# A change to a kernel

A Trainium2 kernel in raw Bass. Each change is traced through the code before it is run; then its result is given, and at the end why.

## The inputs

The reference program's inputs, by name, type and shape:

~~~text
L0_attn_x: float32 [16, 512, 128]
L0_attn_qkv_w: float32 [384, 128]
L0_attn_out_w: float32 [128, 128]
L0_attn_hex_w: float32 [6, 128]
L0_attn_hamming_lambda_logit: float32 []
L0_attn_q6_w: float32 [6, 128]
L0_attn_transforms: float32 [7, 6, 6]
L0_attn_transform_weights: float32 [16, 7]
L0_attn_scale_logit: float32 []
L0_attn_sips_alpha: float32 [1]
L0_attn_sips_beta: float32 [1]
L0_ffn_Wr: float32 [8, 128]
L0_ffn_br: float32 [8]
L0_ffn_W1: float32 [8, 512, 128]
L0_ffn_b1: float32 [8, 512]
L0_ffn_W2: float32 [8, 128, 512]
L0_ffn_b2: float32 [8, 128]
~~~

## The kernel

This version passes the check below. Parts that the changes do not touch are left out, as marked.

~~~python
from contextlib import ExitStack
import concourse.bass as bass
from concourse import mybir
F32 = mybir.dt.float32
BF16 = mybir.dt.bfloat16
I32 = mybir.dt.int32
U32 = mybir.dt.uint32
ALU = mybir.AluOpType
ACT = mybir.ActivationFunctionType
AX = mybir.AxisListType.X
P = 128
B, T, D = 16, 512, 128
H, HD = 16, 8
NT, NE6 = 7, 6
E, F = 8, 512
TT = T // P
NTOK = B * TT
FC = F // P
NSLOT = 72
# ... lines 20 to 23 left out
CH = 2 * T
# ... lines 25 to 45 left out
def build(nc, a, out):
    x_d = a["L0_attn_x"]
    with ExitStack() as ctx:
        def sb(name, shape, dt=F32):
            return ctx.enter_context(nc.sbuf_tensor(name, shape, dt))
        def sem(name):
            return ctx.enter_context(nc.semaphore(name))
        w1_d = nc.dram_tensor("w1_transposed_b1", [E, P, F + FC], F32, kind="Internal").ap()
        w2_d = nc.dram_tensor("w2_transposed_b2", [E, P, F + D], F32, kind="Internal").ap()
        mx_d = nc.dram_tensor("shift_parts", [2, NSHIFT, H * T], BF16, kind="Internal").ap()
        xt_d = nc.dram_tensor("xn_transposed", [B, P, T], F32, kind="Internal").ap()
        xs_d = nc.dram_tensor("x_sorted", [NSLOT * P, D], F32, kind="Internal").ap()
        ys_d = nc.dram_tensor("y_sorted", [NSLOT * P, D], F32, kind="Internal").ap()
        m_d = nc.dram_tensor("mix", [H, NE6 * NE6], F32, kind="Internal").ap()
# ... lines 60 to 64 left out
        z = sb("z", [P, NTOK, D])
        wqkvT = sb("wqkvT", [P, 3 * D])
        woT = sb("woT", [P, D])
# ... lines 68 to 70 left out
        posu = sb("posu", [P, NTOK], U32)
        etile = sb("etile", [P, NSLOT], I32)
        flag = sb("flag", [1, 1], I32)
        mean = sb("mean", [P, NTOK])
        rstd = sb("rstd", [P, NTOK])
        S = sb("S", [P, 2, NC, CH])
        QS = [sb(f"QS{i}", [ROWS, H, T], BF16) for i in range(2)]
        LK = [sb(f"LK{i}", [ROWS, T], BF16) for i in range(2)]
        V1 = [sb(f"V1_{i}", [P, TT, H, HP]) for i in range(2)]
        ps = [ctx.enter_context(nc.psum_tensor(f"bank{i}", [P, T], F32)) for i in range(1)]
        raw = [ctx.enter_context(nc.psum_tensor(f"raw{i}", [P, CH], F32)) for i in range(2)]
        lin = [ctx.enter_context(nc.psum_tensor(f"lin{i}", [P, T], F32)) for i in range(2)]
        pv = ctx.enter_context(nc.psum_tensor("pv", [P, T], F32))
# ... lines 84 to 93 left out
def setup(nc, a, out, g):
    ident, z, wqkvT, woT, hexT, mixS, par = (g[k] for k in ("ident", "z", "wqkvT", "woT", "hexT", "mixS", "par"))
    posu, etile, flag, mean, rstd, S, V1 = (g[k] for k in ("posu", "etile", "flag", "mean", "rstd", "S", "V1"))
    QS, LK, raw, lin, pv, misc = (g[k] for k in ("QS", "LK", "raw", "lin", "pv", "misc"))
    w1_d, w2_d, xt_d, xs_d, m_d, x_d = (g[k] for k in ("w1_d", "w2_d", "xt_d", "xs_d", "m_d", "x_d"))
    SX = 9 * P * 2
    NCLEAR = NSLOT * D // SX
    with ExitStack() as ctx:
        def sb(name, shape, dt=F32):
            return ctx.enter_context(nc.sbuf_tensor(name, shape, dt))
        def sem(name):
            return ctx.enter_context(nc.semaphore(name))
        small_in, x_in, w_in, b1_in = sem("small_in"), [sem(f"x_in{i}") for i in range(4)], sem("w_in"), sem("b1_in")
        const_ok, cleared, zeros_ok = sem("const_ok"), sem("cleared"), sem("zeros_ok")
        pe_small, small_out, act_chain, dve_chain, pool_chain = sem("pe_small"), sem("small_out"), sem("act_chain"), sem("dve_chain"), sem("pool_chain")
        b1_ok, b1_out, b2_out = sem("b1_ok"), sem("b1_out"), sem("b2_out")
        var_ok, root_ok, xn_ok, xnT_full, xnT_ok, lg_full, lg_out, xt_out = (sem(n) for n in (
            "var_ok", "root_ok", "xn_ok", "xnT_full", "xnT_ok", "lg_full", "lg_out", "xt_out"))
        oh_ok, rank_full, stats_ok = sem("oh_ok"), sem("rank_full"), sem("stats_ok")
        mix_exp_in, mix_exp, sig_in, sig_exp, mix_sb, mix_out, mix_in, ones_in = (sem(n) for n in (
            "mix_exp_in", "mix_exp", "sig_in", "sig_exp", "mix_sb", "mix_out", "mix_in", "ones_in"))
        wqkv = sb("wqkv", [P, 3, D])
        wo = sb("wo", [P, D])
        hx = sb("hx", [64, D])
        wr = sb("wr", [E, D])
        wrT = sb("wrT", [P, E])
        brr = sb("brr", [P, E])
        b1 = sb("b1", [E * FC, P])
        b1T = sb("b1T", [P, E * FC])
        b2r = sb("b2r", [P, E, D])
# ... lines 124 to 129 left out
        stats = sb("stats", [P, NTOK, 6])
        tA, tB, tC, tD = (sb(n, [P, NTOK]) for n in ("tA", "tB", "tC", "tD"))
        xn = [sb(f"xn{i}", [P, TT, D]) for i in range(2)]
        xT = [sb(f"xT{i}", [P, T]) for i in range(2)]
        lg = sb("lg", [P, NTOK, E])
        eq = sb("eq", [P, NTOK, E])
        ohf = sb("ohf", [P, NTOK, E])
        ohb = sb("ohb", [P, NTOK, E], BF16)
        scan = [sb(f"scan{i}", [P, NTOK, E]) for i in range(2)]
        cmp = sb("cmp", [P, NSLOT, E])
        sm = sb("sm", [P, 8, E])
        desc = sb("desc", [P, E])
        j128 = sb("j128", [P, NTOK])
        slotid = sb("slotid", [P, NSLOT])
        tri = sb("tri", [P, P], BF16)
        onesb = sb("onesb", [P, P], BF16)
        onesrow = sb("onesrow", [NSHIFT, T], BF16)
        zeros = S[:, 0].rearrange("p c n -> p (c n)")[:, 0:SX]
        NSMALL = 12
        block = ctx.enter_context(nc.Block())
# ... lines 150 to 166 stand in the diff
                for i in range(2):
                    sp.wait_ge(xnT_ok, bp * 2 + i + 2)
                    sp.dma_start(xt_d[bass.ds(bp * 2 + i, 1)].rearrange("b p n -> p (b n)"), xT[i][:]).then_inc(xt_out, 16)
            sp.wait_ge(mix_in, 16)
            sp.wait_ge(xt_out, 16 * B + 1)
            sp.wait_ge(b1_out, 16)
            sp.wait_ge(b2_out, 16)
        @block.scalar
        def _(act):
            act.sem_inc(xnT_ok, 1)
            for k, (dst, src) in enumerate((
                (par[:, 0:1], a["L0_attn_sips_alpha"].rearrange("(a n) -> a n", a=1).to_broadcast([P, 1])),
                (plog[:, 0:1], a["L0_attn_sips_beta"].rearrange("(a n) -> a n", a=1).to_broadcast([P, 1])),
                (plog[:, 1:2], bass.AP(a["L0_attn_hamming_lambda_logit"].tensor, 0, [[0, P], [1, 1]])),
                (plog[:, 2:3], bass.AP(a["L0_attn_scale_logit"].tensor, 0, [[0, P], [1, 1]])),
                (brr[:], a["L0_ffn_br"].rearrange("(a n) -> a n", a=1).to_broadcast([P, E])),
                (b2r[:], bass.AP(a["L0_ffn_b2"].tensor, 0, [[0, P], [D, E], [1, D]])),
                (tw[:], a["L0_attn_transform_weights"]),
                (tr[:], a["L0_attn_transforms"].rearrange("t d e -> t (d e)")),
# ... lines 186 to 193 stand in the diff
            nc.scalar.activation(st16[:, 0:NT], tw[:], ACT.Exp, bias=st16[:, 7:8], scale=2.0).then_inc(mix_exp, 1)
            nc.scalar.activation(plog[:, 4:6], plog[:, 1:3], ACT.Exp, scale=-1.0).then_inc(sig_exp, 1)
            act.wait_ge(mix_sb, 1)
            act.dma_start(g["m_d"], mix[:]).then_inc(mix_out, 16)
            act.wait_ge(mix_out, 16)
            act.dma_start(mixS[HEX0:HEX0 + NE6, 0:H * NE6].rearrange("d (e h) -> d e h", h=H),
# ... lines 200 to 213 stand in the diff
        def _(pool):
            link = Link(pool, pool_chain)
            link(nc.gpsimd.memset(hx[:], 0.0))
            link(nc.gpsimd.memset(zeros, 0.0))
            for i in range(2):
                link(nc.gpsimd.memset(LK[i][:], 0.0))
            nc.gpsimd.memset(onesrow[:], 1.0).then_inc(zeros_ok, 1)
            link(nc.gpsimd.memset(ident[:], 0.0))
            link(nc.gpsimd.affine_select(out=ident[:], in_=ident[:], compare_op=ALU.not_equal, fill=1.0, base=0,
                                         pattern=[[-1, P]], channel_multiplier=1))
            link(nc.gpsimd.memset(onesb[:], 1.0))
            link(nc.gpsimd.affine_select(out=tri[:], in_=onesb[:], compare_op=ALU.is_gt, fill=0.0, base=0,
                                         pattern=[[1, P]], channel_multiplier=-1))
            link(nc.gpsimd.iota(j128[:], pattern=[[P, NTOK]], base=0, channel_multiplier=0, allow_small_or_imprecise_dtypes=True))
# ... lines 228 to 235 left out
        def _(pe):
            pe.sem_inc(xnT_full, 1)
            pe.sem_inc(lg_full, 1)
            pe.wait_ge(const_ok, 1)
            pe.wait_ge(w_in, 96)
            for c in range(3):
                m = nc.tensor.transpose(misc[:, c * D:(c + 1) * D], wqkv[:, c, :], ident[:])
            m.then_inc(pe_small, 1)
            m = nc.tensor.transpose(pv[:, 0:D], wo[:], ident[:])
            m = nc.tensor.transpose(pv[:, D:D + 64], hx[:], ident[0:64, 0:64])
            m = nc.tensor.transpose(pv[:, 192:192 + E], wr[:], ident[0:E, 0:E])
            nc.tensor.transpose(pv[:, 256:256 + E * FC], b1[:], ident[0:E * FC, 0:E * FC]).then_inc(pe_small, 1)
            pe.wait_ge(mix_exp, 2)
            pe.wait_ge(small_out, 3)
            nc.tensor.transpose(misc[0:NT, 0:H], st16[:, 0:NT], ident[0:H, 0:H]).then_inc(pe_small, 1)
            pe.wait_ge(small_out, 4)
            nc.tensor.matmul(misc[0:H, 64:64 + NE6 * NE6], twT[:], tr[:], start=True, stop=True).then_inc(pe_small, 1)
            pe.wait_ge(small_out, 5)
            nc.tensor.matmul(misc[0:1, 128:128 + H], st16[:, 0:1], ident[0:H, 0:H], start=True, stop=True).then_inc(pe_small, 1)
            with pe.Fori(0, B // 2) as bp:
                for i in range(2):
                    pe.wait_ge(xn_ok, bp * 2 + i + 1)
                    pe.wait_ge(xnT_ok, bp * 2 + 1)
# ... lines 259 to 268 stand in the diff
            oh = ohb[:].rearrange("p t e -> p (t e)")
            nc.tensor.matmul(misc[:, 0:T], tri[:], oh, start=True, stop=True).then_inc(rank_full, 1)
            nc.tensor.matmul(lin[0][:, 0:T], onesb[:], oh, start=True, stop=True).then_inc(rank_full, 1)
        @block.vector
# ... lines 273 to 279 stand in the diff
                          misc[:, 0:D].rearrange("p (h d) -> p d h", h=H))
            v.tensor_copy(wqkvT[:, 0:2 * D].rearrange("p (c d h) -> p c d h", c=2, h=H)[:, 1],
                          misc[:, D:2 * D].rearrange("p (h d) -> p d h", h=H))
            v.tensor_copy(wqkvT[:, 2 * D:3 * D], misc[:, 2 * D:3 * D]).then_inc(small_out, 1)
            dve.wait_ge(pe_small, 2)
            dve.wait_ge(w_in, 96)
            v.tensor_copy(woT[:], pv[:, 0:D]).then_inc(small_out, 1)
            v.tensor_copy(hexT[:], pv[:, D:D + 64])
            v.tensor_copy(wrT[:], pv[:, 192:192 + E]).then_inc(small_out, 1)
            v.tensor_copy(b1T[:], pv[:, 256:256 + E * FC]).then_inc(b1_ok, 1)
            dve.wait_ge(small_in, 16 * 8)
            link(v.reduce_max(st16[:, 7:8], tw[:], AX))
            v.tensor_scalar(st16[:, 7:8], st16[:, 7:8], -2.0, None, ALU.mult).then_inc(mix_exp_in, 1)
            dve.wait_ge(mix_exp, 1)
            link(v.reduce_sum(st16[:, 7:8], st16[:, 0:NT], AX))
            link(v.reciprocal(st16[:, 7:8], st16[:, 7:8]))
            v.tensor_scalar(st16[:, 0:NT], st16[:, 0:NT], st16[:, 7:8], None, ALU.mult).then_inc(mix_exp, 1)
            dve.wait_ge(sig_exp, 1)
            link(v.tensor_scalar(plog[:, 4:6], plog[:, 4:6], 1.0, None, ALU.add))
            link(v.reciprocal(par[:, 2:4], plog[:, 4:6]))
            link(v.reciprocal(par[:, 1:2], plog[:, 0:1]))
            link(v.tensor_scalar(par[:, 4:5], par[:, 2:3], 0.5, None, ALU.mult))
            link(v.tensor_scalar(par[:, 5:6], par[:, 3:4], 2.0 / 6.0, None, ALU.mult))
            link(v.tensor_scalar(mixS[0:NE6, HAM0:HAM0 + NE6], ident[0:NE6, 0:NE6], par[0:NE6, 4:5], None, ALU.mult))
            link(v.tensor_copy(mixS[HEX0:HEX0 + NE6, HAM0 + NE6:HAM0 + 2 * NE6], ident[HEX0:HEX0 + NE6, HEX0:HEX0 + NE6]))
            link(v.tensor_copy(mixS[0:NE6, HAM0 + 2 * NE6:NA], ident[0:NE6, 0:NE6]))
            dve.wait_ge(pe_small, 3)
            v.tensor_copy(twT[:], misc[0:NT, 0:H]).then_inc(small_out, 1)
            dve.wait_ge(pe_small, 4)
            v.tensor_scalar(mix[:], misc[0:H, 64:64 + NE6 * NE6], par[0:H, 5:6], None, ALU.mult).then_inc(mix_sb, 1)
            dve.wait_ge(mix_sb, 1)
            v.tensor_reduce(st16[:, 0:1], mix[:], AX, ALU.add, apply_absolute_value=True).then_inc(small_out, 1)
            dve.wait_ge(pe_small, 5)
            link(v.reduce_max(plog[0:1, 6:7], misc[0:1, 128:128 + H], AX))
            link(v.scalar_tensor_tensor(out=plog[0:1, 6:7], in0=par[0:1, 2:3], scalar=3.0, in1=plog[0:1, 6:7],
                                        op0=ALU.mult, op1=ALU.add))
            link(v.tensor_scalar(plog[0:1, 7:8], par[0:1, 0:1], -1.0, None, ALU.mult))
# ... lines 317 to 365 stand in the diff
            link(v.tensor_reduce(tA[:], eq[:], AX, ALU.max))
            link(v.tensor_tensor(ohf[:], eq[:], over_t(tA[:]), ALU.is_equal))
            v.tensor_copy(ohb[:], ohf[:]).then_inc(oh_ok, 1)
            dve.wait_ge(rank_full, 2)
            tot = lin[0][:, 0:T].rearrange("p (t e) -> p t e", e=E)
            link(v.tensor_copy(scan[0][:], tot))
            cur, k = 0, 1
            while k < NTOK:
                link(v.tensor_copy(scan[1 - cur][:, 0:k, :], scan[cur][:, 0:k, :]))
                link(v.tensor_tensor(scan[1 - cur][:, k:, :], scan[cur][:, k:, :], scan[cur][:, 0:NTOK - k, :], ALU.add))
                cur, k = 1 - cur, 2 * k
            incl, other = scan[cur], scan[1 - cur]
            link(v.tensor_copy(sm[:, 0, :], incl[:, NTOK - 1, :]))
            link(v.tensor_tensor(eq[:], over_e(sm[:, 0, :]), over_t(j128[:]), ALU.is_gt))
            link(v.tensor_reduce(sm[:, 1, :], eq[:].rearrange("p t e -> p e t"), AX, ALU.add))
            src, k = 1, 1
            while k < E:
                link(v.tensor_copy(sm[:, src + 1, 0:k], sm[:, src, 0:k]))
                link(v.tensor_tensor(sm[:, src + 1, k:], sm[:, src, k:], sm[:, src, 0:E - k], ALU.add))
                src, k = src + 1, 2 * k
            link(v.tensor_tensor(sm[:, 5, :], sm[:, src, :], sm[:, 1, :], ALU.subtract))
            link(v.tensor_scalar(sm[:, 6, :], sm[:, 5, :], float(P), None, ALU.mult))
            link(v.tensor_tensor(incl[:], incl[:], tot, ALU.subtract))
            link(v.tensor_tensor(other[:], misc[:, 0:T].rearrange("p (t e) -> p t e", e=E), incl[:], ALU.add))
            link(v.tensor_tensor(other[:], other[:], over_e(sm[:, 6, :]), ALU.add))
            link(v.tensor_tensor(other[:], other[:], ohf[:], ALU.mult))
            link(v.tensor_reduce(tA[:], other[:], AX, ALU.add))
            link(v.tensor_copy(posu[:], tA[:]))
            link(v.tensor_tensor(cmp[:], slotid[:].rearrange("p (t a) -> p t a", a=1).to_broadcast([P, NSLOT, E]),
                                 sm[:, src, :].rearrange("p (a e) -> p a e", a=1).to_broadcast([P, NSLOT, E]), ALU.is_ge))
            link(v.tensor_reduce(slotid[:], cmp[:], AX, ALU.add))
# ... lines 397 to 406 stand in the diff
    "ffn": sorted(ATTN_JOBS + MERGE_JOBS + F_JOBS),
    "plain": sorted(ATTN_JOBS + MERGE_JOBS),
    "last": sorted(MERGE_JOBS),
}
NU = 2 * NC
MAXIMA_AT = (NQ - 2, 6)
PV_AT = {2: [0], 4: [1, 3], 6: [2]}
SCATTERS = [4, 8, 10, 10]
RELUS = [(1, 0, "A"), (1, 1, "A"), (1, 2, "A"), (2, 0, "B"), (2, 1, "B"), (3, 2, "B")]
GATHERS = [[0, 3, 7, 7], [7, 7, 7, 7]]
F_FROM, F_TO = 2, 14
assert (F_TO - F_FROM) * 2 * FG == NSLOT
N_RAW_IN, N_LIN_IN = 9, 18
def turn(b, kind, job):
    names = [j[2] for j in KINDS[kind]]
    n = len(PROLOGUE) + names.index(job)
    if kind == "first":
        return n
    n += len(KINDS["first"])
    if kind == "second":
        return n
    n += len(KINDS["second"])
    if kind == "ffn":
        return (b - F_FROM) * len(KINDS["ffn"]) + n
    n += len(KINDS["ffn"]) * (F_TO - F_FROM)
    if kind == "plain":
        return n
    return n + len(KINDS["plain"])
TAIL_TURN = turn(B - 1, "last", KINDS["last"][-1][2]) + 1
def each_batch(eng, body):
    body(0, 0, "first")
    body(1, 1, "second")
    with eng.Fori(0, (F_TO - F_FROM) // 2) as bp:
        body(bp * 2 + F_FROM, 0, "ffn")
        body(bp * 2 + F_FROM + 1, 1, "ffn")
    body(B - 2, 0, "plain")
    body(B - 1, 1, "last")
def following(b, pb, q):
    return (b, pb, q + 1) if q + 1 < NQ else (b + 1, 1 - pb, 0)
def layer(nc, a, out, g):
    z, wqkvT, woT, hexT, mixS, par, ident, S = (g[k] for k in ("z", "wqkvT", "woT", "hexT", "mixS", "par", "ident", "S"))
    QS, LK, V1, raw, lin, pv, misc = (g[k] for k in ("QS", "LK", "V1", "raw", "lin", "pv", "misc"))
    xt_d, qp_d, kp_d, ap_d, hp_d = (g[k] for k in ("xt_d", "qp_d", "kp_d", "ap_d", "hp_d"))
    w1_d, w2_d, xs_d, ys_d = (g[k] for k in ("w1_d", "w2_d", "xs_d", "ys_d"))
    etile, posu, mean, rstd = (g[k] for k in ("etile", "posu", "mean", "rstd"))
    with ExitStack() as ctx:
        def sb(name, shape, dt=F32):
            return ctx.enter_context(nc.sbuf_tensor(name, shape, dt))
        def sem(name):
            return ctx.enter_context(nc.semaphore(name))
# ... lines 457 to 463 left out
        at = sb("at", [P, TT, D])
        rec = sb("rec", [P, TT, QH])
        w1 = [sb(f"w1_{i}", [P, F + FC]) for i in range(FG)]
        w2 = [sb(f"w2_{i}", [P, F + D]) for i in range(FG)]
        one = sb("one", [P, 1])
        xin = sb("xin", [P, FG, D])
        xsT = sb("xsT", [P, FG, P])
        hid = [sb(f"hid{i}", [P, FC, P]) for i in range(FG)]
        ysb = sb("ysb", [P, FG, D])
# ... lines 473 to 490 left out
        def turns_before_maxima(b, kind):
            return turn(b, kind, KINDS[kind][0][2]) + len([j for j in KINDS[kind] if j[:2] < MAXIMA_AT])
        def jobs_at(kind, s, u):
            return [j[2] for j in KINDS[kind] if j[:2] == (s, u)]
# ... lines 495 to 498 left out
        mx = sb("mx", [P, H * TT])
        mrest = tmax[0:H * TT, 0:P]
        mparts = sb("mparts", [H * TT, NSHIFT, P], BF16)
# ... lines 502 to 504 left out
        NPX = 2 * H * TT + 1
        HT = H * TT
# ... lines 507 to 510 left out
        def _(pe):
            mm = nc.tensor.matmul
            pe.sem_inc(raw_full, 1)
            pe.sem_inc(lin_full, 1)
            pe.sem_inc(pv_done, 1)
            def fill_raw(bf, pf, q, c):
                n = (bf * NQ + q) * NC + c
                if not (isinstance(n, int) and n < 2):
# ... lines 519 to 522 left out
                for cc, col, j, kt, qs in PARTS:
                    if cc == c:
                        h = q * QH + j
                        m = mm(raw[(q + c) % 2][:, col:col + T - qs], RK[pf][:, h, kt * P:(kt + 1) * P],
                               QS[pf][:, h, qs:T], start=True, stop=True)
                m.then_inc(raw_full, 1)
            def fill_lin(bf, pf, q, u):
                c, half = u // 2, u % 2
                n = (bf * NQ + q) * NU + u
                if not (isinstance(n, int) and n < 2):
                    pe.wait_ge(s_done, n - 1)
                for cc, col, j, kt, qs in PARTS:
                    if cc == c and col // T == half:
                        h = q * QH + j
                        m = mm(lin[half][:, col - half * T:col - half * T + T - qs], LK[pf][:, kt * P:(kt + 1) * P],
                               QS[pf][:, h, qs:T], start=True, stop=True)
                m.then_inc(lin_full, 1)
            def weigh(pb, q, kts):
                for kt in kts:
                    for cc, col, j, k, qs in PARTS:
                        if k == kt:
                            m = mm(pv[j * HP:(j + 1) * HP, qs:T], V1[pb][:, kt, q * QH + j, :],
                                   S[:, q % 2, cc, col:col + T - qs], start=(kt == 0), stop=(kt == 2))
                return m
            def turn_tiles(src, n=TT):
# ... lines 548 to 550 left out
            def job(name, n, b, pb):
                if not (isinstance(n, int) and n == 0):
                    pe.wait_ge(misc_used, n)
                bn, pn = b + 1, 1 - pb
                k = (b - F_FROM) * 2 + (1 if name[-1] == "B" else 0)
                if name == "q":
                    pe.wait_ge(xt_in[pn], (bn - pn) * 8 + 16)
                    m = mm(misc[:], wqkvT[:, 0:D], xTr[pn][:], start=True, stop=True)
                elif name == "k":
                    m = mm(misc[:], wqkvT[:, D:2 * D], xTr[pn][:], start=True, stop=True)
                elif name == "codes":
                    m = mm(misc[0:64], hexT[:], xTr[pn][:], start=True, stop=True)
                elif name == "mixed":
                    m = mm(misc[:], mixS[:], ht[:], start=True, stop=True)
                elif name == "v":
                    for t in range(TT):
                        m = mm(misc[:, t * P:(t + 1) * P], xTr[pn][:, t * P:(t + 1) * P], wqkvT[:, 2 * D:3 * D],
# ... lines 568 to 571 left out
                elif name == "proj":
                    for t in range(TT):
# ... lines 574 to 594 left out
            def turn_outputs(b, s):
                pe.wait_ge(oT_ok, b * NQ + s + 1)
                for t in range(TT):
                    m = nc.tensor.transpose(pv[:, t * P:(t + 1) * P], oT[:, t * P:(t + 1) * P], ident[:])
                m.then_inc(o_full, 1)
            def maxima(bn, pn, n):
# ... lines 601 to 603 left out
                pe.sem_inc(waited_pe, 1)
                with pe.Fori(0, H) as h:
                    for qt in range(TT):
                        w, t = (qt + 1) * P, bn * NPX + (h * TT + qt) * 2
                        query = QS[pn][0:SHIFT0, bass.ds(h, 1), qt * P:w].rearrange("r h n -> r (h n)")
                        pe.wait_ge(px_used, t + 1)
                        mm(misc[:, 0:w], query, RK[pn][0:SHIFT0, bass.ds(h, 1), 0:w].rearrange("r h n -> r (h n)"),
# ... lines 611 to 615 left out
                pe.sem_inc(waited_pe, 1)
# ... lines 617 to 630 left out
            def body(b, pb, kind):
                for s in range(NQ):
                    bf, pf, qf = following(b, pb, s)
                    last_front = kind == "last" and s == NQ - 2
                    front = not (kind == "last" and s == NQ - 1)
                    for u in range(NU):
                        c = u // 2
                        if front:
# ... lines 639 to 642 left out
                            if u % 2 == 0:
                                if c + 2 < NC:
                                    fill_raw(bf, pf, qf, c + 2)
                                elif not last_front:
                                    if (s, u) == MAXIMA_AT:
                                        with general(pe):
                                            maxima(b + 1, 1 - pb, turns_before_maxima(b, kind))
                                    fill_raw(*following(bf, pf, qf), c + 2 - NC)
                        if u in PV_AT:
# ... lines 652 to 656 left out
                            m = weigh(pb, s, PV_AT[u])
                            if u == 6:
                                m.then_inc(pv_done, 1)
                        for name in jobs_at(kind, s, u):
                            job(name, turn(b, kind, name), b, pb)
# ... lines 662 to 664 left out
            job("merge", TAIL_TURN, B, 0)
            job("proj", TAIL_TURN + 1, B, 0)
        @block.scalar
        def _(act):
            def tanh(bf, q, c):
                n = (bf * NQ + q) * NC + c
                act.wait_ge(raw_full, n + 2)
                if c == 0 and not (isinstance(n, int) and n == 0):
                    act.wait_ge(pv_done, bf * NQ + q)
                nc.scalar.activation(S[:, q % 2, c, :], raw[(q + c) % 2][:], ACT.Tanh).then_inc(t_done, 1)
            def exp(bf, q, c0, c1):
                act.wait_ge(s_done, (bf * NQ + q) * (2 * NC) + 2 * c1)
                x = S[:, q % 2, c0:c1, :]
                nc.scalar.activation(x, x, ACT.Exp).then_inc(e_done, 1)
            def codes(n):
                act.wait_ge(misc_full, n + 1)
                nc.scalar.activation(ht[:], misc[0:64], ACT.Tanh).then_inc(misc_used, 1)
            def maxima(bn):
                with act.Fori(0, H) as h:
                    for qt in range(TT):
                        w, i = (qt + 1) * P, h * TT + qt
# ... lines 686 to 688 left out
            codes(PROLOGUE.index("codes"))
# ... lines 690 to 696 left out
            def body(b, pb, kind):
                for s in range(NQ):
                    bf, _, qf = following(b, pb, s)
# ... lines 700 to 708 left out
                    if s == 0 and kind != "last":
                        codes(turn(b, kind, "codes"))
# ... lines 711 to 717 left out
        def _(dve):
            v = nc.vector
            dve.sem_inc(o_used, 1)
# ... lines 721 to 724 left out
            def add(bf, q, c, half):
                n = (bf * NQ + q) * NC + c
                if half == 0:
                    dve.wait_ge(t_done, n + 1)
                dve.wait_ge(lin_full, n * 2 + half + 2)
                x = S[:, q % 2, c, half * T:(half + 1) * T]
                v.scalar_tensor_tensor(out=x, in0=x, scalar=par[:, 0:1], in1=lin[half][:], op0=ALU.mult,
                                       op1=ALU.add).then_inc(s_done, 1)
            def take(name, n, b, pb):
                bn, pn = b + 1, 1 - pb
                first = isinstance(b, int) and b < 0
                dve.wait_ge(misc_full, n + 1)
                if name == "q":
                    if not first:
                        dve.wait_ge(split_ok["a"], b + 1)
                    v.tensor_scalar(sQ[:], misc[:], par[:, 1:2], None, ALU.mult).then_inc(misc_used, 1)
                elif name == "k":
                    if not first:
                        dve.wait_ge(split_ok["k"], b + 1)
                    v.tensor_copy(sK[:], misc[:]).then_inc(misc_used, 1)
                elif name == "mixed":
                    dve.wait_ge(split_ok["q"], b + 2)
                    v.tensor_copy(sA[:], misc[:]).then_inc(misc_used, 1)
                elif name == "v":
                    if not first:
                        dve.wait_ge(pv_done, b * NQ + 1)
                    v.tensor_copy(V1[pn][:, :, :, 0:HD], misc[:].rearrange("p (t h d) -> p t h d", t=TT, h=H)).then_inc(misc_used, 1)
                elif name == "merge":
                    v.tensor_copy(aT[:], misc[:]).then_inc(misc_used, 1)
                elif name == "proj":
                    bp = b - 1
                    zb = z[:, bass.ds(bp * TT, TT), :]
                    v.tensor_tensor(zb, misc[:].rearrange("p (t d) -> p t d", t=TT), zb, ALU.add).then_inc(misc_used, 1)
# ... lines 758 to 766 left out
                elif name[0] == "h":
                    i = int(name[1])
                    v.tensor_tensor(hid[i][:], misc[:].rearrange("p (c n) -> p c n", c=FC),
                                    w1[i][:, F:F + FC].rearrange("p (c a) -> p c a", a=1).to_broadcast([P, FC, P]),
                                    ALU.add).then_inc(misc_used, 1)
                elif name[0] == "y":
                    i, k = int(name[1]), (b - F_FROM) * 2 + (1 if name[-1] == "B" else 0)
                    if i == 0:
                        dve.wait_ge(y_out, k * 16 + 1)
                    v.tensor_tensor(ysb[:, i, :], misc[:, 0:P], w2[i][:, F:F + D], ALU.add).then_inc(misc_used, 1)
            def take_outputs(b, s):
                dve.wait_ge(o_full, b * NQ + s + 1)
                o = pv[:].rearrange("p (t j r) -> p t j r", t=TT, j=QH)
                v.reciprocal(rec[:], o[:, :, :, HD]).then_inc(rec_ok, 1)
                dve.wait_ge(rec_ok, b * NQ + s + 1)
                v.tensor_tensor(at[:, :, s * QH * HD:(s + 1) * QH * HD].rearrange("p t (j d) -> p t j d", j=QH),
                                o[:, :, :, 0:HD],
                                rec[:].rearrange("p t (j a) -> p t j a", a=1).to_broadcast([P, TT, QH, HD]),
                                ALU.mult).then_inc(o_used, 1)
            def normalise(tile):
# ... lines 787 to 789 left out
                v.tensor_scalar(xs[i], z[:, tile, :], mean[:, tile:tile + 1], rstd[:, tile:tile + 1],
                                ALU.subtract, ALU.mult).then_inc(xs_ok, 1)
            def add_back(tile):
                i = tile % NXS
                dve.wait_ge(yg_in[i], tile // NXS * 16 + 16)
                v.tensor_tensor(z[:, tile, :], z[:, tile, :], xs[i], ALU.add).then_inc(sum_ok, 1)
            def maxima(bn):
                with dve.Fori(0, H) as h:
                    for qt in range(TT):
                        w, i = (qt + 1) * P, h * TT + qt
                        dve.wait_ge(px_full, bn * NPX + i * 2 + 2)
                        v.scalar_tensor_tensor(out=tmax[:, 0:w], in0=tmax[:, 0:w], scalar=par[:, 0:1], in1=misc[:, 0:w],
                                               op0=ALU.mult, op1=ALU.add).then_inc(px_sum, 1)
                        dve.wait_ge(px_sum, (bn * HT + i) * 2 + 1)
                        v.tensor_tensor(tmax[:, w - P:w], tmax[:, w - P:w], hidden[:], ALU.add).then_inc(px_sum, 1)
                        dve.wait_ge(px_sum, (bn * HT + i) * 2 + 2)
                        v.tensor_reduce(mx[:, bass.ds(i, 1)], tmax[:, 0:w], AX, ALU.max, negate=True).then_inc(px_max, 1)
                        dve.sem_inc(px_used, 1)
# ... lines 808 to 810 left out
                link(v.tensor_tensor(mrest, m, mparts[:, 0, :], ALU.subtract))
                link(v.tensor_copy(mparts[:, 1, :], mrest))
                link(v.tensor_tensor(mparts[:, 2, :], mrest, mparts[:, 1, :], ALU.subtract))
                dve.sem_inc(px_used, 1)
            dve.sem_inc(px_used, 1)
            dve.sem_inc(px_max, 1)
            for n, name in enumerate(PROLOGUE):
                if name != "codes":
                    take(name, n, -1, 1)
            dve.wait_ge(hidden_ok, 2)
            with general(dve):
                maxima(0)
            for u in range(NU):
# ... lines 824 to 829 stand in the diff
                    tiles = []
                    if kind in ("first", "second"):
                        t0 = b * (NTOK // 2) + first_tile(SCATTERS, s)
                        tiles = range(t0, t0 + SCATTERS[s])
                    if kind in ("plain", "last"):
                        counts, n = GATHERS[0] + GATHERS[1], (b - B + 2) * NQ + s
                        tiles = range(first_tile(counts, max(n - 1, 0)), first_tile(counts, n))
                    for u in range(NU):
                        if u == 8:
                            dve.wait_ge(pv_done, b * NQ + s + 2)
                            v.tensor_copy(oT[:], pv[:]).then_inc(oT_ok, 1)
                        if front:
                            add(bf, qf, u // 2, u % 2)
                        if u == 0 and s > 0:
                            take_outputs(b, s - 1)
                        elif u == 0 and kind != "first":
                            take_outputs(b - 1, NQ - 1)
                        for p in pending:
# ... lines 848 to 851 left out
                        pending = [(name, turn(b, kind, name), b, pb) for name in jobs_at(kind, s, u) if name != "codes"]
                        if u < len(tiles):
                            (normalise if kind in ("first", "second") else add_back)(tiles[u])
            each_batch(dve, body)
            take_outputs(B - 1, NQ - 1)
            take("merge", TAIL_TURN, B, 0)
            take("proj", TAIL_TURN + 1, B, 0)
            for tile in range(sum(GATHERS[0] + GATHERS[1][:-1]), NTOK):
                add_back(tile)
        @block.gpsimd
        def _(pool):
            gp = nc.gpsimd
            ones_t = one[:].to_broadcast([P, T])
# ... lines 865 to 868 left out
            def mask(b, s, first):
                Sq = S[:, s % 2]
                pool.wait_ge(e_done, (b * NQ + s) * 3 + (2 if first else 3))
                pool.sem_inc(waited, 1)
                if first:
# ... lines 874 to 883 left out
            def split(n, bn, k):
# ... lines 885 to 889 left out
                elif not (isinstance(bn, int) and bn == 0):
# ... lines 891 to 895 left out
                link(gp.tensor_tensor(pt[:, 0, :], src, ones_t, ALU.mult))
                link(gp.tensor_tensor(r, src, pt[:, 0, :], ALU.subtract))
                link(gp.tensor_tensor(pt[:, 1, :], r, ones_t, ALU.mult))
                gp.tensor_tensor(pt[:, 2, :], r, pt[:, 1, :], ALU.subtract).then_inc(split_ok[n], 1)
                pool.wait_ge(split_ok[n], bn + 1)
            def scatter(tile):
                pool.wait_ge(xs_ok, tile + 1)
                gp.indirect_dma_start(out=xs_d, out_offset=bass.IndirectOffsetOnAxis(ap=posu[:, tile:tile + 1], axis=0),
                                      in_=xs[tile % NXS], in_offset=None).then_inc(xs_sent[tile % NXS], 16)
            def gather(tile):
                if tile >= NXS:
                    pool.wait_ge(sum_ok, tile - NXS + 1)
                gp.indirect_dma_start(out=xs[tile % NXS], out_offset=None, in_=ys_d,
                                      in_offset=bass.IndirectOffsetOnAxis(ap=posu[:, tile:tile + 1], axis=0)).then_inc(yg_in[tile % NXS], 16)
            def relu(k, i, n):
                pool.wait_ge(misc_used, n + 1)
                pool.sem_inc(waited, 1)
                gp.tensor_scalar(hid[i][:], hid[i][:], 0.0, None, ALU.max).then_inc(relu_ok, 1)
            for n, name in (("q", "q"), ("k", "k"), ("a", "mixed")):
                split(n, 0, PROLOGUE.index(name))
            def body(b, pb, kind):
                for s in range(NQ):
                    mask(b, s, True)
                    mask(b, s, False)
                    for at_s, n, name in ((0, "q", "q"), (0, "k", "k"), (1, "a", "mixed")):
                        if s == at_s and kind != "last":
                            split(n, b + 1, turn(b, kind, name))
                    if kind in ("first", "second"):
                        for i in range(SCATTERS[s]):
                            scatter(b * (NTOK // 2) + first_tile(SCATTERS, s) + i)
                    if kind == "ffn":
                        for at_s, i, group in RELUS:
                            if s == at_s:
                                relu((b - F_FROM) * 2 + "AB".index(group), i, turn(b, kind, f"h{i}{group}"))
                    if kind in ("plain", "last"):
                        if kind == "plain" and s == 1:
                            pool.wait_ge(y_all, 1)
                        n = (b - B + 2) * NQ + s
                        for i in range(GATHERS[b - B + 2][s]):
                            gather(first_tile(GATHERS[0] + GATHERS[1], n) + i)
                if kind == "second":
                    for i in range(NXS):
                        pool.wait_ge(xs_sent[i], (NTOK - i + NXS - 1) // NXS * 16)
                    pool.sem_inc(xs_done, 1)
            each_batch(pool, body)
            for tile in range(sum(GATHERS[0] + GATHERS[1]), NTOK):
                gather(tile)
        @block.sync
        def _(sp):
            sp.sem_inc(y_out, 1)
            def load_x(b, pb):
                src = xt_d[b] if isinstance(b, int) else xt_d[bass.ds(b, 1)].rearrange("b p n -> p (b n)")
                sp.dma_start(xTr[pb][:], src).then_inc(xt_in[pb], 16)
            def stack_q(bn, pn):
# ... lines 950 to 952 left out
                if not (isinstance(bn, int) and bn == 0):
# ... lines 954 to 965 left out
            def stack_a(bn, pn):
# ... lines 967 to 978 left out
                for t in range(NTERM):
# ... lines 980 to 983 left out
                    sp.dma_start(QS[pn][row:row + NE6],
                                 ap_d[pn, QPART[t], HAM0:HAM0 + NE6].rearrange("e (a n) -> e a n", a=1).to_broadcast([NE6, H, T])).then_inc(lin_in[pn], 16)
            def load_experts(e):
                if e >= 2:
                    n = e - 2
                    kind, b = ("first", 0) if n < E // 2 else ("second", 1)
                    sp.wait_ge(misc_full, turn(b, kind, f"w{n % (E // 2) * 2 + 1}") + 1)
# ... lines 991 to 993 left out
            def store_expert(b, kind, i):
                e = b * (E // 2) + i // 2
                sp.wait_ge(misc_used, turn(b, kind, f"w{i}") + 1)
# ... lines 997 to 1000 left out
            def expert(s):
                sp.sem_inc(waited_sp, 1)
                return sp.value_load(etile[0:1, bass.ds(s, 1)], min_val=0, max_val=E - 1)
            def load_rows(k, before):
                sp.wait_ge(misc_full, before("fx") + 1)
                sp.dma_start(xin[:], xs_d[bass.ds(k * (FG * P), FG * P), :].rearrange("(i p) d -> p i d", p=P)).then_inc(fx_in, 16)
            def load_w1(k, i, before):
                sp.wait_ge(misc_used, before(f"h{i}") + 1)
                e = expert(k * FG + i)
                sp.dma_start(w1[i][:], w1_d[bass.ds(e, 1)].rearrange("e p f -> p (e f)")).then_inc(w1_in[i], 16)
            def load_w2(k, i, before):
                sp.wait_ge(misc_used, before(f"y{i}") + 1)
                e = expert(k * FG + i)
                sp.dma_start(w2[i][:], w2_d[bass.ds(e, 1)].rearrange("e p f -> p (e f)")).then_inc(w2_in, 16)
            def store_rows(k, n):
                sp.wait_ge(misc_used, n + 1)
                sp.dma_start(ys_d[bass.ds(k * (FG * P), FG * P), :].rearrange("(i p) d -> p i d", p=P), ysb[:]).then_inc(y_out, 16)
# ... lines 1018 to 1032 left out
            def body(b, pb, kind):
                bn, pn = b + 1, 1 - pb
                k = (b - F_FROM) * 2 if kind == "ffn" else None
                if kind in ("first", "second"):
# ... lines 1037 to 1052 left out
                if kind == "ffn":
                    prior = lambda j: turn(b - 1, kind, j + "B")
# ... lines 1055 to 1061 left out
                    own = lambda j: turn(b, kind, j + "A")
# ... lines 1063 to 1070 left out
                    store_rows(k, turn(b, kind, "y2A"))
                    store_rows(k + 1, turn(b, kind, "y2B"))
                if kind == "plain":
                    sp.wait_ge(y_out, NSLOT // FG * 16 + 1)
                    sp.sem_inc(y_all, 1)
# ... lines 1076 to 1080 left out
                if kind in ("first", "second", "ffn"):
                    sp.wait_ge(misc_full, turn(b, kind, "q") + 1)
                    load_x(b + 2, pb)
            each_batch(sp, body)
            def store_out(b):
                sp.wait_ge(sum_ok, (b + 1) * TT)
                if b == B - 1:
                    sp.wait_ge(misc_used, TAIL_TURN + 2)
                sp.dma_start(out[b].rearrange("(t p) d -> p t d", p=P), z[:, b * TT:(b + 1) * TT, :]).then_inc(final_out, 16)
            for b in range(B):
                store_out(b)
            sp.wait_ge(final_out, 16 * B)
# ... lines 1093 to 1108 left out
~~~

## The check

Each version is built for the chip and then run in the instruction-level simulator with its race detector on. The run must end, and the outputs must be finite and agree with the reference within bounds. A version can fail by a data race, a semaphore race, a deadlock, NaN or inf, wrong values, a read of memory that it has not written, or a refusal by the build. The simulator fills memory that was never written with NaN and refuses most reads of bytes that still belong to an earlier tile.

## Change 1, to the kernel above

~~~diff
--- before.py
+++ after.py
@@ -150,17 +150,21 @@
         @block.sync
         def _(sp):
             sp.sem_inc(xt_out, 1)
+            def load_tokens(i):
+                q = NTOK // 4
+                sp.dma_start(z[:, i * q:(i + 1) * q, :],
+                             x_d[4 * i:4 * i + 4].rearrange("b (t p) d -> p (b t) d", p=P)).then_inc(x_in[i], 16)
+            load_tokens(0)
             sp.dma_start(wqkv[:], a["L0_attn_qkv_w"].rearrange("(c p) d -> p c d", p=P)).then_inc(w_in, 16)
             sp.dma_start(wo[:], a["L0_attn_out_w"]).then_inc(w_in, 16)
+            load_tokens(1)
             sp.wait_ge(zeros_ok, 1)
             sp.dma_start(hx[0:NE6], a["L0_attn_hex_w"]).then_inc(w_in, 16)
             sp.dma_start(hx[HEX0:HEX0 + NE6], a["L0_attn_q6_w"]).then_inc(w_in, 16)
             sp.dma_start(wr[:], a["L0_ffn_Wr"]).then_inc(w_in, 16)
             sp.dma_start(b1[:], a["L0_ffn_b1"].rearrange("e (c p) -> (e c) p", p=P)).then_inc(w_in, 16)
-            for i in range(4):
-                q = NTOK // 4
-                sp.dma_start(z[:, i * q:(i + 1) * q, :],
-                             x_d[4 * i:4 * i + 4].rearrange("b (t p) d -> p (b t) d", p=P)).then_inc(x_in[i], 16)
+            load_tokens(2)
+            load_tokens(3)
             sp.wait_ge(b1_ok, 1)
             sp.dma_start(w1_d[:, :, F:F + FC].rearrange("e p c -> p e c"), b1T[:].rearrange("p (e c) -> p e c", c=FC)).then_inc(b1_out, 16)
             with sp.Fori(0, B // 2) as bp:
@@ -186,8 +190,6 @@
             )):
                 act.dma_start(dst, src).then_inc(small_in, 16)
             act.wait_ge(zeros_ok, 1)
-            for i in range(NCLEAR):
-                act.dma_start(xs_d.rearrange("(p r) d -> p (r d)", p=P)[:, i * SX:(i + 1) * SX], zeros).then_inc(cleared, 16)
             for i in range(2):
                 act.dma_start(LK[i][SHIFT0:ROWS, :], onesrow[:]).then_inc(ones_in, 16)
             act.wait_ge(mix_exp_in, 1)
@@ -200,14 +202,24 @@
                           g["m_d"].rearrange("h (d e) -> d e h", e=NE6), allow_slow_non_contiguous=True).then_inc(mix_in, 16)
             act.wait_ge(small_in, 16 * 8)
             act.dma_start(w2_d[:, :, F:F + D].rearrange("e p d -> p e d"), b2r[:]).then_inc(b2_out, 16)
-            act.wait_ge(var_ok, 1)
-            nc.scalar.activation(rstd[:], tB[:], ACT.Sqrt).then_inc(root_ok, 1)
-            with act.Fori(0, B // 2) as bp:
+            def root(half):
+                act.wait_ge(var_ok, half + 1)
+                cols = slice(half * NTOK // 2, (half + 1) * NTOK // 2)
+                nc.scalar.activation(rstd[:, cols], tB[:, cols], ACT.Sqrt).then_inc(root_ok, 1)
+            def turned(bp):
                 for i in range(2):
                     act.wait_ge(xnT_full, bp * 2 + i + 2)
                     act.wait_ge(xt_out, bp * 32 + 1)
                     act.wait_ge(lg_full, bp * 2 + 1)
                     nc.scalar.copy(xT[i][:], lin[i][:]).then_inc(xnT_ok, 1)
+            root(0)
+            for i in range(NCLEAR):
+                act.dma_start(xs_d.rearrange("(p r) d -> p (r d)", p=P)[:, i * SX:(i + 1) * SX], zeros).then_inc(cleared, 16)
+            with act.Fori(0, B // 4) as bp:
+                turned(bp)
+            root(1)
+            with act.Fori(0, B // 4) as bp:
+                turned(bp + B // 4)
             act.wait_ge(ones_in, 32)
             act.wait_ge(cleared, 16 * NCLEAR)
         @block.gpsimd
@@ -259,10 +271,11 @@
                     for t in range(TT):
                         m = nc.tensor.transpose(lin[i][:, t * P:(t + 1) * P], xn[i][:, t, :], ident[:])
                     m.then_inc(xnT_full, 1)
+                for i in range(2):
                     pe.wait_ge(xnT_ok, bp * 2 + i + 2)
                     pe.wait_ge(lg_out, bp * 2 + i + 1)
                     for t in range(TT):
-                        m = nc.tensor.matmul(pv[:, t * E:(t + 1) * E], xT[i][:, t * P:(t + 1) * P], wrT[:],
+                        m = nc.tensor.matmul(raw[i][:, t * E:(t + 1) * E], xT[i][:, t * P:(t + 1) * P], wrT[:],
                                              start=True, stop=True)
                     m.then_inc(lg_full, 1)
             pe.wait_ge(oh_ok, 1)
@@ -273,7 +286,50 @@
         def _(dve):
             link = Link(dve, dve_chain)
             v = nc.vector
-            dve.sem_inc(lg_out, 1)
+            dve.sem_inc(lg_out, 2)
+            def token_stats(bp):
+                for t in range(2 * TT):
+                    tile = bp * (2 * TT) + t
+                    m = v.bn_stats(stats[:, bass.ds(tile, 1), :], z[:, bass.ds(tile, 1), :])
+                m.then_inc(stats_ok, 1)
+            def half_stats(half):
+                dve.wait_ge(stats_ok, (half + 1) * B // 4)
+                cols = slice(half * NTOK // 2, (half + 1) * NTOK // 2)
+                me, mo, qe, qo = (stats[:, cols, k] for k in (1, 4, 2, 5))
+                mn, rs, a1, b1_, c1, d1 = (x[:, cols] for x in (mean, rstd, tA, tB, tC, tD))
+                link(v.tensor_tensor(a1, me, mo, ALU.add))
+                link(v.tensor_scalar(mn, a1, 0.5, None, ALU.mult))
+                link(v.tensor_tensor(a1, me, mo, ALU.subtract))
+                link(v.tensor_tensor(a1, a1, a1, ALU.mult))
+                link(v.tensor_scalar(a1, a1, 0.25, None, ALU.mult))
+                link(v.tensor_tensor(b1_, qe, qo, ALU.add))
+                link(v.scalar_tensor_tensor(out=b1_, in0=b1_, scalar=1.0 / D, in1=a1, op0=ALU.mult, op1=ALU.add))
+                v.tensor_scalar(b1_, b1_, 1e-5, None, ALU.add).then_inc(var_ok, 1)
+                dve.wait_ge(root_ok, half + 1)
+                link(v.reciprocal(c1, rs))
+                link(v.tensor_tensor(d1, c1, c1, ALU.mult))
+                link(v.tensor_tensor(d1, d1, b1_, ALU.mult))
+                link(v.tensor_scalar(d1, d1, -0.5, 1.5, ALU.mult, ALU.add))
+                link(v.tensor_tensor(rs, c1, d1, ALU.mult))
+            def normalise_pair(bp):
+                for i in range(2):
+                    if not (isinstance(bp, int) and bp == 0):
+                        dve.wait_ge(xnT_full, bp * 2 + i)
+                    for t in range(TT):
+                        tile = (bp * 2 + i) * TT + t
+                        m = v.tensor_scalar(xn[i][:, t, :], z[:, bass.ds(tile, 1), :], mean[:, bass.ds(tile, 1)],
+                                            rstd[:, bass.ds(tile, 1)], ALU.subtract, ALU.mult)
+                    m.then_inc(xn_ok, 1)
+            def logits_out(bp):
+                for i in range(2):
+                    dve.wait_ge(lg_full, bp * 2 + i + 2)
+                    v.tensor_tensor(lg[:, bass.ds((bp * 2 + i) * TT, TT), :],
+                                    raw[i][:, 0:TT * E].rearrange("p (t e) -> p t e", e=E),
+                                    brr[:].rearrange("p (a e) -> p a e", a=1).to_broadcast([P, TT, E]), ALU.add).then_inc(lg_out, 1)
+            for i in range(2):
+                dve.wait_ge(x_in[i], 16)
+                with dve.Fori(0, B // 8) as bp:
+                    token_stats(bp + i * (B // 8))
             link(v.memset(mixS[:], 0.0))
             dve.wait_ge(pe_small, 1)
             v.tensor_copy(wqkvT[:, 0:2 * D].rearrange("p (c d h) -> p c d h", c=2, h=H)[:, 0],
@@ -317,49 +373,27 @@
             link(v.tensor_tensor(plog[0:1, 7:8], plog[0:1, 7:8], par[0:1, 0:1], ALU.max))
             link(v.tensor_tensor(plog[0:1, 6:7], plog[0:1, 6:7], plog[0:1, 7:8], ALU.add))
             link(v.tensor_scalar(flag[:], plog[0:1, 6:7], SAFE_RANGE, None, ALU.is_le))
-            for i in range(4):
+            for i in (2, 3):
                 dve.wait_ge(x_in[i], 16)
-                with dve.Fori(0, 4) as b:
-                    for t in range(TT):
-                        tile = (b + 4 * i) * TT + t
-                        m = v.bn_stats(stats[:, bass.ds(tile, 1), :], z[:, bass.ds(tile, 1), :])
-                    m.then_inc(stats_ok, 1)
-            dve.wait_ge(stats_ok, B)
-            me, mo, qe, qo = (stats[:, :, k] for k in (1, 4, 2, 5))
-            link(v.tensor_tensor(tA[:], me, mo, ALU.add))
-            link(v.tensor_scalar(mean[:], tA[:], 0.5, None, ALU.mult))
-            link(v.tensor_tensor(tA[:], me, mo, ALU.subtract))
-            link(v.tensor_tensor(tA[:], tA[:], tA[:], ALU.mult))
-            link(v.tensor_scalar(tA[:], tA[:], 0.25, None, ALU.mult))
-            link(v.tensor_tensor(tB[:], qe, qo, ALU.add))
-            link(v.scalar_tensor_tensor(out=tB[:], in0=tB[:], scalar=1.0 / D, in1=tA[:], op0=ALU.mult, op1=ALU.add))
-            v.tensor_scalar(tB[:], tB[:], 1e-5, None, ALU.add).then_inc(var_ok, 1)
-            dve.wait_ge(root_ok, 1)
-            link(v.reciprocal(tC[:], rstd[:]))
-            link(v.tensor_tensor(tD[:], tC[:], tC[:], ALU.mult))
-            link(v.tensor_tensor(tD[:], tD[:], tB[:], ALU.mult))
-            link(v.tensor_scalar(tD[:], tD[:], -0.5, 1.5, ALU.mult, ALU.add))
-            link(v.tensor_tensor(rstd[:], tC[:], tD[:], ALU.mult))
-            def logits_out(b, i):
-                dve.wait_ge(lg_full, b * 2 + i + 2)
-                v.tensor_tensor(lg[:, bass.ds((b * 2 + i) * TT, TT), :],
-                                pv[:, 0:TT * E].rearrange("p (t e) -> p t e", e=E),
-                                brr[:].rearrange("p (a e) -> p a e", a=1).to_broadcast([P, TT, E]), ALU.add).then_inc(lg_out, 1)
-            with dve.Fori(0, B // 2) as bp:
-                for i in range(2):
-                    dve.wait_ge(xnT_full, bp * 2 + 1)
-                    for t in range(TT):
-                        tile = (bp * 2 + i) * TT + t
-                        m = v.tensor_scalar(xn[i][:, t, :], z[:, bass.ds(tile, 1), :], mean[:, bass.ds(tile, 1)],
-                                            rstd[:, bass.ds(tile, 1)], ALU.subtract, ALU.mult)
-                    m.then_inc(xn_ok, 1)
-                for i in range(2):
-                    logits_out(bp, i)
+            half_stats(0)
+            normalise_pair(0)
+            with dve.Fori(0, B // 4 - 1) as bp:
+                token_stats(bp + B // 4)
+                normalise_pair(bp + 1)
+                logits_out(bp)
+            token_stats(B // 2 - 1)
+            half_stats(1)
+            normalise_pair(B // 4)
+            logits_out(B // 4 - 1)
+            with dve.Fori(0, B // 4 - 1) as bp:
+                normalise_pair(bp + B // 4 + 1)
+                logits_out(bp + B // 4)
+            logits_out(B // 2 - 1)
             def over_t(ap):
                 return ap.rearrange("p (t a) -> p t a", a=1).to_broadcast([P, NTOK, E])
             def over_e(ap):
                 return ap.rearrange("p (a e) -> p a e", a=1).to_broadcast([P, NTOK, E])
-            dve.wait_ge(lg_out, B + 1)
+            dve.wait_ge(lg_out, B + 2)
             link(v.tensor_reduce(tA[:], lg[:], AX, ALU.max))
             link(v.tensor_tensor(eq[:], lg[:], over_t(tA[:]), ALU.is_ge))
             link(v.tensor_tensor(eq[:], eq[:], over_e(desc[:]), ALU.mult))
@@ -397,10 +431,11 @@
             link(v.tensor_scalar(etile[:], slotid[:], float(E - 1), None, ALU.min))
 PROLOGUE = ["q", "k", "codes", "mixed", "v"]
 MERGE_JOBS = [(0, 2, "merge"), (0, 9, "proj")]
-ATTN_JOBS = [(0, 1, "q"), (0, 3, "k"), (0, 5, "codes"), (0, 7, "mixed"), (1, 9, "v")]
+ATTN_JOBS = [(0, 1, "q"), (0, 3, "k"), (0, 5, "codes"), (0, 7, "mixed"), (3, 9, "v")]
 W_JOBS = [(1, 1, "w0"), (1, 4, "w1"), (1, 7, "w2"), (2, 1, "w3"), (2, 4, "w4"), (2, 7, "w5"), (3, 1, "w6"), (3, 4, "w7")]
-F_JOBS = [(1, 1, "fxA"), (1, 3, "h0A"), (1, 5, "h1A"), (1, 7, "h2A"), (2, 1, "y0A"), (2, 2, "y1A"), (2, 3, "fxB"),
-          (2, 4, "y2A"), (2, 5, "h0B"), (2, 7, "h1B"), (3, 1, "h2B"), (3, 3, "y0B"), (3, 5, "y1B"), (3, 7, "y2B")]
+F_JOBS = [(1, 1, "fxA"), (1, 3, "h0A"), (1, 5, "h1A"), (1, 7, "h2A"), (2, 0, "y0A"), (2, 1, "y1A"), (2, 2, "fxB"),
+          (2, 3, "y2A"), (2, 5, "h0B"), (2, 7, "h1B"), (3, 1, "h2B"), (3, 3, "y0B"), (3, 5, "y1B"), (3, 7, "y2B")]
+assert all(j[:2] < (3, 9) for j in MERGE_JOBS + W_JOBS + F_JOBS)
 KINDS = {
     "first": sorted(ATTN_JOBS + W_JOBS),
     "second": sorted(ATTN_JOBS + MERGE_JOBS + W_JOBS),
@@ -824,6 +859,8 @@
                 add(0, 0, u // 2, u % 2)
             def body(b, pb, kind):
                 pending = []
+                if kind != "first":
+                    pending = [("v", turn(b, kind, KINDS[kind][0][2]) - 1, b - 1, 1 - pb)]
                 for s in range(NQ):
                     bf, _, qf = following(b, pb, s)
                     front = not (kind == "last" and s == NQ - 1)
~~~

### Trace

1. Hunks in order.
- SP setup: z loads become `load_tokens(0..3)`, interleaved with the weight loads; touches `z`, `x_in[i]`.
- ACT setup: the four `xs_d` clears move after `root(0)`. The root is split in halves (`var_ok`, `root_ok`, `rstd`, `tB`) and the copy loop becomes two loops of 4 trips.
- PE setup: both transposes come first, then both logit matmuls, now into `raw[i]` instead of `pv`.
- DVE setup: `lg_out` starts at 2; new helpers reorder stats, normalising and logits; the final wait is B + 2.
- Job tables: "v" moves from (1,9) to (3,9). y0A, y1A, fxB and y2A move one unit earlier. An assert is added.
- DVE layer body: `pending` starts with the "v" of the body before.

2. Does each stats read find loaded tokens? `token_stats(bp)` covers 8 tiles. i=0 gives bp 0,1, tiles 0..15, after `x_in[0]`. i=1 gives bp 2,3, tiles 16..31, after `x_in[1]`. One load is 16 tiles, so these match. Calls 4..7 cover tiles 32..63, after the waits for `x_in` 2 and 3. `stats_ok` rises once per call: 4 for half 0 and 8 for half 1, equal to `(half + 1) * B // 4`. Load 0 precedes every SP wait and load 1 precedes the `zeros_ok` wait, so the early DVE wait cannot form a cycle.

3. Could `half_stats(1)` disturb half 0? Columns are 0:32 and 32:64 of mean, rstd, tA..tD. ACT writes only its half of `rstd`, after `var_ok`, and DVE waits `root_ok` at half+1. Each dependent DVE operation goes through `link`, except the 1e-5 add, which `var_ok`, ACT's root and the `root_ok` wait order; the last product too goes through `link` before normalising reads `rstd`.

4. `xn[i]` reuse: `normalise_pair(p)` waits `xnT_full >= 2p+i`. PE starts the count at 1, and after pair p-1, item i, it is 1+2(p-1)+i+1 = 2p+i. First trip p=1 needs 2 and 3; p=4 needs 8 and 9; p=7 needs 14 and 15. Each is exactly the transpose that frees the buffer.

5. `raw[i]`: PE waits `lg_out >= 2p+i+1`. The start of 2 plus the logits of pair p-1, item i, gives 2+2(p-1)+i+1 = 2p+i+1. At p=0 the needs 1 and 2 are met by the initial 2. `logits_out(p)` waits `lg_full >= 2p+i+2`, with PE at 1+2p+i+1. The two raw tensors are 4 KiB per partition each, in separate banks, so PE on one and DVE on the other do not meet in a bank. The PSUM page warns of concurrent accesses to one bank and quadrant; these waits exclude that. Nonaccumulating matmuls with `start=True` lose no needed sum. The total 2+16 equals the final B+2.

6. `lin[i]` and `xT[i]`: PE needs `xnT_ok >= 2p+1`, all copies of earlier pairs. ACT needs `lg_full >= 2p+1`, all earlier logits, and `xt_out >= 32p+1`, every earlier store's full increment. At p=4 the second ACT loop uses 9 and 129, consistent with its offset. The final matmul into `lin[0]` follows `oh_ok`, which follows all logits and hence all copies.

7. Can the split loops stop each other? DVE's first loop ends with normalise 3 and `logits_out(2)`. ACT's `turned(3)` needs `xnT_full` 9, provided by pair 3, and `lg_full` 7, provided by pair 2. PE's pair 2 logits need `lg_out` 5 and 6, given by `logits_out(1)`. Then ACT reaches `root(1)`, whose `var_ok` 2 DVE gives before waiting `root_ok` 2. DVE then issues pair 4 before `logits_out(3)`. Pair 7 is normalised in the last loop trip, then `logits_out(7)` closes. No cycle appears.

8. Clears: `zeros` views S and Pool fills it before `zeros_ok`; no printed setup instruction rewrites S. ACT holds `cleared` to 64 at the end, before the scatters of the next block. The engine shift in time alone does not expose `xs_d`.

9. F jobs: relative order remains h2A, y0A, y1A, fxB, y2A, h0B. The relus stand after the masks of Pool step 1 and depend on takes that DVE makes no later than (1,8). `turn` is computed from names, so the counts follow. `turns_before_maxima` also drops "v" from its count because (3,9) is not below (2,6).

10. Carried "v": the first job of a body has turn n, so the carried turn is n-1. The assert and the sort make "v" the last job of each earlier kind. For "last", the first job is merge and n-1 is plain's "v". `take` gets b-1 and 1-pb, so its `pn` is pb and its wait is `pv_done >= (b-1)*NQ+1`, all products of batch b-2, the previous readers of that V1 buffer. "first" keeps an empty list, since the prologue takes its own "v".

11. `xTr[pb]`: the SP overwrite waits for this body's q in `misc_full`. PE issues the earlier body's "v" before q, and the Trainium skill's TensorE page says matmuls complete in program order. The load is safe.

12. Is V1 written before `weigh(pb, 0, [0])` at u=2? In second, ffn and plain, q at (0,1) waits `misc_used >= n`, which includes the take of "v". In "last" there is no q; merge's wait stands after the product at u=2. DVE at u=0 runs an add, `take_outputs`, then the carried take. A wait on `o_used` alone would not cover that take, since its increment comes before.

13. Could `s_done` cover it? `fill_lin` waits `s_done >= n-1`. Filling unit 2 at u=2 needs only the add of u=0, before the take. Filling unit 3 or 4 there would need the add of u=1 or 2, after the take, and would order V1. The call, and the waits in front of `weigh`, are in lines left out. Printed lines therefore show neither a covering wait nor its absence.

14. Setup counts close exactly, and the layer's turns and parities close. The riskiest access is the V1 read in the last body. For the other bodies `pe.wait_ge(misc_used, n)` of q closes it; for the last one the closing line would have to be the fill or product wait among the lines left out. If that is missing, a data race on V1 is the first failure. No printed line establishes a fault, so the forecast is a pass with substantial doubt.

Verdict before the run: it passes the check (chance of passing: 57 in 100).

### Result

The version passed the check.

## Why change 1 passed

A near version failed with a data race:

~~~text
PsumBankConflict: PSUM bank conflict (core 0): DVE READ(pv) and the earlier PE WRITE(pv) both use PSUM bank 7, partitions 0-31, and nothing orders them: the earlier instruction is PE instruction #26 and engine DVE is only synchronized with PE instructions through #22.
Prior Instruction I-280 :  PE Matmult out=[dt.float32@pv_set+56:[[512, 128], [1, 8]]] in=[dt.float32@wrT_set:[[8, 128], [1, 8]], dt.float32@xT1_set+384:[[512, 128], [1, 128]]] start_tensor_calc=True stop_tensor_calc=True tile_size=(128, 128) tile_position=(0, 0)  update:S[lg_full]++1
[cut]
~~~

From that version to this one:

~~~diff
--- before.py
+++ after.py
@@ -276,5 +276,5 @@
                     pe.wait_ge(lg_out, bp * 2 + i + 1)
                     for t in range(TT):
-                        m = nc.tensor.matmul(pv[:, (i * TT + t) * E:(i * TT + t + 1) * E], xT[i][:, t * P:(t + 1) * P], wrT[:],
+                        m = nc.tensor.matmul(raw[i][:, t * E:(t + 1) * E], xT[i][:, t * P:(t + 1) * P], wrT[:],
                                              start=True, stop=True)
                     m.then_inc(lg_full, 1)
@@ -325,5 +325,5 @@
                     dve.wait_ge(lg_full, bp * 2 + i + 2)
                     v.tensor_tensor(lg[:, bass.ds((bp * 2 + i) * TT, TT), :],
-                                    pv[:, i * TT * E:(i + 1) * TT * E].rearrange("p (t e) -> p t e", e=E),
+                                    raw[i][:, 0:TT * E].rearrange("p (t e) -> p t e", e=E),
                                     brr[:].rearrange("p (a e) -> p a e", a=1).to_broadcast([P, TT, E]), ALU.add).then_inc(lg_out, 1)
             for i in range(2):
~~~

The easiest place to break is the logits handoff between PE and DVE. The change writes `dve.sem_inc(lg_out, 2)`, so in the first pair PE meets `pe.wait_ge(lg_out, bp * 2 + i + 1)` for both items, needs 1 and 2, before DVE has read anything. DVE starts item 0 at `lg_full` 2, while PE may already be writing item 1.

The near version kept both items in `pv`, at disjoint columns. Its message shows a PE write at `pv_set+56`, which is (1 * 4 + 3) * 8: item 1, last tile. DVE was ordered only through PE #22, four matmuls before #26. The message names bank 7, partitions 0-31; the PSUM page gives the rule that two engines may not use one bank and quadrant at once, whatever the columns.

Here `matmul(raw[i][:, t * E:(t + 1) * E]` and the matching read of `raw[i]` put the items in separate tensors of 4 KiB per partition, so in separate banks. Reuse of one `raw[i]` is ordered: pair p item i needs `lg_out` 2p+i+1, exactly 2 plus the outputs through pair p-1 item i. The old kernel shared `pv` safely because `lg_out` started at 1 and each item's matmuls waited for the previous item's read. No chip run is shown.

The trace in hindsight. Step 5 decided it: it recounted `lg_out` and gave separate banks as the reason PE and DVE do not meet, which is the near version's fault. One sentence of step 9 is too wide: its limit of (1,8) holds for the A relus of Pool step 1, while the B relus stand in steps 2 and 3 and wait for the takes of h0B, h1B and h2B, which come at (2,6), (2,8) and (3,2). The other steps hold. Steps 12 and 13 left open whether the carried "v" is ordered before `weigh(pb, 0, [0])` in the "last" body. They rested on left-out lines: the fill call and the waits before `weigh`. The pass settles that the race detector found nothing unordered there; it does not show which unseen wait orders it, so an `s_done` wait through a fill is only likely. It settles nothing about the chip.

To carry over. When a change raises a semaphore's initial credit so that two items can be in flight, check that the items lie in different PSUM banks, since disjoint columns of one bank still conflict between engines.
